# A change to a kernel

A Trainium2 kernel in Tile for eight cores. Each change is traced through the code before it is run; then its result is given, and at the end why.

## The inputs

From the reference program:

~~~python
kernel_name = 'mk_conv_seq_d2_conv_nchw1024_r2_ce673d'
~~~

The reference program's inputs, by name, type and shape, before any split over the cores:

~~~text
x: bfloat16 [32, 512, 14, 14]
L0_conv_w1: bfloat16 [128, 512, 1, 1]
L0_conv_b1: bfloat16 [128]
L0_conv_g1: bfloat16 [128]
L0_conv_be1: bfloat16 [128]
L0_conv_w2: bfloat16 [128, 128, 3, 3]
L0_conv_b2: bfloat16 [128]
L0_conv_g2: bfloat16 [128]
L0_conv_be2: bfloat16 [128]
L0_conv_w3: bfloat16 [512, 128, 1, 1]
L0_conv_b3: bfloat16 [512]
L0_conv_g3: bfloat16 [512]
L0_conv_be3: bfloat16 [512]
L0_conv_residual_scale: bfloat16 [1]
L1_conv_w1: bfloat16 [128, 512, 1, 1]
L1_conv_w2: bfloat16 [128, 128, 3, 3]
L1_conv_w3: bfloat16 [512, 128, 1, 1]
L1_conv_bias1b: bfloat16 [1]
L1_conv_bias2a: bfloat16 [1]
L1_conv_bias2b: bfloat16 [1]
L1_conv_bias3a: bfloat16 [1]
L1_conv_bias3b: bfloat16 [1]
L1_conv_rscale: bfloat16 [1]
L1_conv_rbias: bfloat16 [1]
~~~

## The kernel

This version passes the check below. Lines that stand in the diff are not repeated here, as marked.

~~~python
from contextlib import ExitStack
import numpy as np
import concourse.bass as bass
import concourse.tile as tile
from concourse import mybir
from concourse.libnrt import (
    PhysicalAddress,
    get_dma_mask_from_physical,
    logical_to_physical_core_id,
)
BF = mybir.dt.bfloat16
F32 = mybir.dt.float32
ACTF = mybir.ActivationFunctionType
ALU = mybir.AluOpType
AX = mybir.AxisListType
ET = mybir.EngineType
N_CORES = 8
IMGS = 4
HW = 196
NJ = 4
NPIX = 32 * HW
EPS = 1e-5
def input_shard_spec():
    return {"x": (("core_a", "core_b", "hbm"), None, None, None)}
def kernel(tc, ins, outs):
    nc = tc.nc
# ... lines 27 to 33 stand in the diff
            const[r, 128] = 1.0 / NPIX
            const[r, 129] = -1.0 / NPIX
# ... lines 36 to 75 stand in the diff
            )
        SC = [
            "L0_conv_residual_scale",
            "L1_conv_bias1b",
            "L1_conv_bias2a",
            "L1_conv_bias2b",
            "L1_conv_bias3a",
            "L1_conv_bias3b",
            "L1_conv_rscale",
            "L1_conv_rbias",
# ... lines 86 to 347 stand in the diff
                return phys, PhysicalAddress.from_phys(phys, node_id=arm.node_id_4)
            for arm in tc.SwitchCoreId([ET.Pool]):
                me = arm.logical % N_CORES
                p0, pa0 = rank_pa(arm, 0)
                if me == 0:
                    tot = sum(
                        get_dma_mask_from_physical(rank_pa(arm, r)[0], p0).bit_count()
                        for r in range(1, N_CORES)
# ... lines 356 to 362 stand in the diff
                    for n in range(IMGS):
# ... lines 364 to 370 stand in the diff
                        )
            pid = nc.sync.partition_id()
            with tc.If(pid == 0):
                for n in range(IMGS):
                    nc.sync.dma_start(
                        out=out[n].rearrange("(p j) h w -> p (j h w)", p=128),
                        in_=os_[n][:].rearrange("p j f -> p (j f)"),
                    )
                for n in range(IMGS):
                    for r in range(1, N_CORES):
                        nc.sync.dma_start(
                            out=out[4 * r + n].rearrange("(p j) h w -> p (j h w)", p=128),
                            in_=slots[:, 7 * n + r - 1, :],
                        )
~~~

## The check

Each version is built for the chip and then run in the instruction-level simulator with its race detector on. The run must end, and the outputs must be finite and agree with the reference within bounds. A version can fail by a data race, a semaphore race, a deadlock, NaN or inf, wrong values, a read of memory that it has not written, or a refusal by the build. The simulator fills memory that was never written with NaN and refuses most reads of bytes that still belong to an earlier tile. Tile gives a tile its slot at its first write; tiles of one tag take their slots in the order in which the code first writes them, while other ready work may be reordered; a deadlock over slots is found when the kernel is built. The race detector takes semaphore waits and drains, with what follows from them, as order. Queue order serves between TensorE's matmuls and transposes, except in the row-tile case below; on another engine it does not order a compute instruction's write after an earlier compute instruction's read, whatever the distance. It also counts as data races, when nothing orders them, two engines on one PSUM bank and 32-partition quadrant, reads included; two matmuls from different row tiles of one tiling mode into one bank and quadrant; and two Pool instructions in which different Q7 cores both read or both write the same 16 partitions, the cores being counted from each operand's start partition. A wait on an engine's compute instruction covers its earlier compute instructions. Most reads of SBUF or PSUM bytes last written under another tensor's name are refused, padding included.

## Change 1, to the kernel above

~~~diff
--- before.py
+++ after.py
@@ -27,7 +27,7 @@
     out = outs[0]
     x = ins["x"]
     GROUPS = [list(range(N_CORES))]
-    const = np.zeros((128, 132), np.float32)
+    const = np.zeros((128, 136), np.float32)
     const[:, :128] = np.eye(128)
     for r in range(16):
         if r % 2 == 0:
@@ -36,40 +36,65 @@
         else:
             const[r, 130] = 1.0 / NPIX
     const[16, 130] = 1.0
+    for r in range(32):
+        const[r, 131] = 1.0 / NPIX
+        const[r, 132 + r % 4] = 1.0 / NPIX
+    const[32, 132:136] = 1.0
     const_dram = nc.inline_tensor(const)
     with ExitStack() as ctx:
         sb = ctx.enter_context(tc.sbuf_pool(name="sb", bufs=1))
         ps = ctx.enter_context(tc.psum_pool(name="ps", bufs=1))
-        def acc(name):
-            return ps.tile([128, 512], F32, tag="acc", bufs=6, name=name)
-        xs = [sb.tile([128, NJ * HW], BF, name=f"x{n}") for n in range(IMGS)]
+        def bank(i, name, shape=(128, 512), dt=F32):
+            return ps.tile(list(shape), dt, tag=f"b{i}", bufs=1, name=name)
+        xs = [sb.tile([128, NJ, HW], BF, name=f"x{n}") for n in range(IMGS)]
         w1n = [sb.tile([128, 512], BF, name=f"w1n{l}") for l in range(2)]
         w2n = [sb.tile([128, 1152], BF, name=f"w2n{l}") for l in range(2)]
         w3n = [sb.tile([128, 512], BF, name=f"w3n{l}") for l in range(2)]
-        cst = sb.tile([128, 132], F32, name="cst")
+        cst = sb.tile([128, 136], F32, name="cst")
         identb = sb.tile([128, 128], BF, name="identb")
         gb = sb.tile([128, 12], BF, name="gb")
         gf = sb.tile([128, 12], F32, name="gf")
         scal = sb.tile([1, 8], BF, name="scal")
         ones = sb.tile([1, 128], BF, name="ones")
-        expo = sb.tile([128, 4], F32, name="expo")
-        recv = [
-            sb.tile([17, w], F32, name=f"recv{k}") for k, w in enumerate((128, 128, 512))
-        ]
+        junk = sb.tile([128, 512], BF, name="junk")
+        junkv = sb.tile([128, 512], BF, name="junkv")
+        recv = [sb.tile([17, 128], F32, name=f"recv{k}") for k in range(2)]
+        recvm = sb.tile([32, 128], F32, name="recvm")
+        recvq = sb.tile([33, 128], F32, name="recvq")
         slots = sb.tile([128, 28, NJ * HW], BF, name="slots")
         def col(name):
             return ins[name].rearrange("(p o) -> p o", o=1)
-        nc.sync.dma_start(out=w1n[0][:], in_=ins["L0_conv_w1"].rearrange("o i h w -> o (i h w)"))
-        for n in range(IMGS):
-            eng = nc.scalar if n < 2 else nc.sync
-            eng.dma_start(out=xs[n][:], in_=x[n].rearrange("(p j) h w -> p (j h w)", p=128))
+        def load_x(eng, n):
+            eng.dma_start(
+                out=xs[n][:].rearrange("p j f -> p (j f)"),
+                in_=x[n].rearrange("(p j) h w -> p (j h w)", p=128),
+            )
+        def load_w(eng, l, which):
+            if which == 3:
+                eng.dma_start(
+                    out=w3n[l][:],
+                    in_=ins[f"L{l}_conv_w3"].rearrange("(p j) i h w -> p (j i h w)", j=NJ),
+                )
+            else:
+                t = (w1n if which == 1 else w2n)[l]
+                eng.dma_start(
+                    out=t[:], in_=ins[f"L{l}_conv_w{which}"].rearrange("o i h w -> o (i h w)")
+                )
+        nc.gpsimd.memset(identb[:], 1.0)
+        nc.gpsimd.affine_select(
+            out=identb[:], in_=identb[:], compare_op=ALU.is_equal, fill=0.0, base=0,
+            pattern=[[-1, 128]], channel_multiplier=1,
+        )
+        load_w(nc.sync, 0, 1)
+        load_x(nc.scalar, 0)
+        load_x(nc.sync, 1)
+        load_x(nc.scalar, 2)
+        load_x(nc.sync, 3)
         nc.gpsimd.dma_start(out=cst[:], in_=const_dram[:, :])
-        nc.sync.dma_start(out=w2n[0][:], in_=ins["L0_conv_w2"].rearrange("o i h w -> o (i h w)"))
+        load_w(nc.sync, 0, 2)
+        load_w(nc.sync, 0, 3)
         for c, nm in enumerate(["L0_conv_g1", "L0_conv_be1", "L0_conv_g2", "L0_conv_be2"]):
             nc.sync.dma_start(out=gb[:, c : c + 1], in_=col(nm))
-        nc.sync.dma_start(
-            out=w3n[0][:], in_=ins["L0_conv_w3"].rearrange("(p j) i h w -> p (j i h w)", j=NJ)
-        )
         for c, nm in enumerate(["L0_conv_g3", "L0_conv_be3"]):
             nc.sync.dma_start(
                 out=gb[:, 4 + 4 * c : 8 + 4 * c], in_=ins[nm].rearrange("(p j) -> p j", j=NJ)
@@ -86,262 +111,406 @@
         ]
         for c, nm in enumerate(SC):
             nc.sync.dma_start(out=scal[:, c : c + 1], in_=col(nm))
-        nc.sync.dma_start(out=w1n[1][:], in_=ins["L1_conv_w1"].rearrange("o i h w -> o (i h w)"))
-        nc.sync.dma_start(out=w2n[1][:], in_=ins["L1_conv_w2"].rearrange("o i h w -> o (i h w)"))
-        nc.sync.dma_start(
-            out=w3n[1][:], in_=ins["L1_conv_w3"].rearrange("(p j) i h w -> p (j i h w)", j=NJ)
-        )
-        for k in range(3):
-            nc.vector.memset(recv[k][:], EPS)
-        nc.vector.memset(ones[:], 1.0)
-        nc.vector.memset(expo[:], -0.5)
-        nc.vector.tensor_copy(identb[:], cst[:, :128])
         a1p = [sb.tile([128, 16, 16], BF, name=f"a1p{n}") for n in range(IMGS)]
         c1p = [sb.tile([128, 16, 16], BF, name=f"c1p{n}") for n in range(IMGS)]
-        for t in a1p + c1p:
-            nc.gpsimd.memset(t[:], 0.0)
         w1t = [sb.tile([128, NJ, 128], BF, name=f"w1t{l}") for l in range(2)]
         w2t = [sb.tile([128, 9, 128], BF, name=f"w2t{l}") for l in range(2)]
         w3t = [sb.tile([128, NJ, 128], BF, name=f"w3t{l}") for l in range(2)]
-        def transposes(dst, views, eng):
-            nb = len(views)
-            pt = ps.tile([128, 8, 128], BF, tag="tr", bufs=1, name=f"tr{nc.next_id()}")
-            for i, v in enumerate(views):
-                nc.tensor.transpose(pt[:, i, :], v, identb[:])
-            if eng == "v":
-                nc.vector.tensor_copy(dst, pt[:, :nb, :])
-            else:
-                nc.scalar.copy(dst, pt[:, :nb, :])
-        def w1_views(l):
-            v = w1n[l][:].rearrange("o (p j) -> o j p", j=NJ)
-            return [v[:, j, :] for j in range(NJ)]
-        def w2_views(l):
-            v = w2n[l][:].rearrange("o (i t) -> o t i", t=9)
-            return [v[:, t, :] for t in range(9)]
-        def w3_views(l):
-            v = w3n[l][:].rearrange("p (j i) -> p j i", j=NJ)
-            return [v[:, j, :] for j in range(NJ)]
-        def prep_w(l, which):
-            if which == 1:
-                transposes(w1t[l][:], w1_views(l), "v")
-            elif which == 2:
-                vs = w2_views(l)
-                transposes(w2t[l][:, 0:5, :], vs[:5], "a")
-                transposes(w2t[l][:, 5:9, :], vs[5:], "v")
-            else:
-                transposes(w3t[l][:], w3_views(l), "a")
-        junk = sb.tile([128, 512], BF, name="junk")
-        junkv = sb.tile([128, 512], BF, name="junkv")
+        sc = sb.tile([128, 8], F32, name="sc")
+        sp = sb.tile([128, 2], F32, name="sp")
+        g3 = sb.tile([128, 8], F32, name="g3")
+        lb = sb.tile([128, 4], F32, name="lb")
+        qa = sb.tile([128, 4], F32, name="qa")
+        qb = sb.tile([128, 4], F32, name="qb")
+        tiny = sb.tile([128, 2], F32, name="tiny")
+        w1v = [w1n[l][:].rearrange("o (p j) -> o j p", j=NJ) for l in range(2)]
+        w2v = [w2n[l][:].rearrange("o (i t) -> o t i", t=9) for l in range(2)]
+        w3v = [w3n[l][:].rearrange("p (j i) -> p j i", j=NJ) for l in range(2)]
         with tc.collective(
             replica_groups=GROUPS,
-            shared_outs=[recv[0][0:16, :], recv[1][0:16, :], recv[2][0:16, :], slots[:]],
-            sems=3 + IMGS,
-        ) as cc:
-            def bn_params(k, rows, nb, gcol, bcol, scale, bias):
-                rsb = sb.tile([2, 128 * nb], F32, name=f"rsb{k}")
-                nc.vector.tensor_copy(rsb[:], rows[0:2, : 128 * nb])
+            shared_outs=[
+                recv[0][0:16, :], recv[1][0:16, :], recvm[:], recvq[0:32, :], slots[:],
+            ],
+            sems=4 + IMGS,
+        ) as cc, tc.manual_schedule(engines={ET.PE, ET.Activation, ET.DVE}):
+            nc.vector.memset(junk[:], 0.0)
+            for t in recv:
+                nc.vector.memset(t[:], EPS)
+            nc.vector.memset(recvq[:], EPS)
+            nc.vector.memset(ones[:], 1.0)
+            nc.vector.memset(qb[:], 0.0)
+            nc.vector.memset(tiny[:], 1.0)
+            for t in a1p + c1p:
+                nc.gpsimd.memset(t[:], 0.0)
+            nc.scalar.activation(tiny[:, 1:2], tiny[:, 0:1], ACTF.Exp)
+            def warm(p, k):
+                for _ in range(k):
+                    nc.tensor.matmul(
+                        p[:, :], lhsT=junk[:, :128], rhs=junk[:], start=True, stop=True
+                    )
+            def transp(b, views, dst, engs):
+                pt = bank(b, f"tr{nc.next_id()}", (128, 8, 128), BF)
+                for i, v in enumerate(views):
+                    nc.tensor.transpose(pt[:, i, :], v, identb[:])
+                nb = len(views)
+                if engs == "v":
+                    nc.vector.tensor_copy(dst, pt[:, :nb, :])
+                else:
+                    nc.scalar.copy(dst, pt[:, :nb, :])
+            def exchange(k, rows_ps, rsb, dst, np_):
+                nc.vector.tensor_copy(rsb[:], rows_ps)
                 inc = cc.remote_dma_broadcast_einops(
-                    recv[k][0:16, :], rsb[:], remote_sem=cc.sems[k], repeat="R p c -> S (R p) c"
-                )
+                    dst, rsb[:], remote_sem=cc.sems[k], repeat="R p c -> S (R p) c"
+                )
+                return inc
+            def bn_params(k, inc, gcol, bcol, red):
                 cc.wait_inc(cc.sems[k], inc, acquire=[recv[k][0:16, :]])
-                red = ps.tile([128, nb, 3], F32, tag="ar", bufs=1, name=f"red{k}")
-                for j in range(nb):
-                    nc.tensor.matmul(
-                        red[:, j, :],
-                        lhsT=recv[k][:, j * 128 : (j + 1) * 128],
-                        rhs=cst[0:17, 128:131],
-                        start=True,
-                        stop=True,
-                    )
-                st = sb.tile([128, nb, 3], F32, name=f"st{k}")
-                nc.vector.tensor_copy(st[:], red[:])
-                m, nm, q = st[:, :, 0], st[:, :, 1], st[:, :, 2]
-                v = sb.tile([128, nb], F32, name=f"v{k}")
-                rstd = sb.tile([128, nb], F32, name=f"rstd{k}")
-                nc.vector.tensor_tensor(out=v[:], in0=m, in1=nm, op=ALU.mult)
-                nc.vector.tensor_tensor(out=v[:], in0=v[:], in1=q, op=ALU.add)
-                nc.gpsimd.tensor_tensor(out=rstd[:], in0=v[:], in1=expo[:, 0:nb], op=ALU.pow)
-                nc.vector.tensor_tensor(out=scale[:], in0=rstd[:], in1=gcol, op=ALU.mult)
-                nc.vector.tensor_tensor(out=bias[:], in0=scale[:], in1=nm, op=ALU.mult)
-                nc.vector.tensor_tensor(out=bias[:], in0=bias[:], in1=bcol, op=ALU.add)
-            prep_w(0, 1)
-            y1 = []
+                nc.tensor.matmul(
+                    red[:, 0:3], lhsT=recv[k][:], rhs=cst[0:17, 128:131], start=True, stop=True
+                )
+                pr = sb.tile([128, 8], F32, name=f"pr{k}")
+                v, nmg, r, s, b, l = (pr[:, i : i + 1] for i in range(6))
+                nc.vector.tensor_scalar(
+                    out=v, in0=red[:, 0:1], scalar1=red[:, 1:2], scalar2=red[:, 2:3],
+                    op0=ALU.mult, op1=ALU.add,
+                )
+                nc.vector.tensor_tensor(out=nmg, in0=red[:, 1:2], in1=gcol, op=ALU.mult)
+                nc.scalar.activation(l, v, ACTF.Ln)
+                nc.scalar.activation(r, l, ACTF.Exp, scale=-0.5)
+                nc.vector.tensor_tensor(out=s, in0=r, in1=gcol, op=ALU.mult)
+                nc.vector.tensor_scalar(
+                    out=b, in0=r, scalar1=nmg, scalar2=bcol, op0=ALU.mult, op1=ALU.add
+                )
+                return s, b
+            def sq_sum(p, st, n):
+                nc.vector.reduce_sum(out=st[:, 0, n : n + 1], in_=p[:, :HW], axis=AX.X)
+                nc.scalar.activation(
+                    junkv[:, :HW], p[:, :HW], ACTF.Square, accum_out=st[:, 1, n : n + 1]
+                )
+            def rows_of(rows, st):
+                for n in range(IMGS):
+                    nc.tensor.matmul(
+                        rows[0:2, :128], lhsT=st[:, :, n], rhs=cst[:, :128],
+                        start=n == 0, stop=n == IMGS - 1,
+                    )
+            y1 = [bank(n, f"y1_{n}") for n in range(IMGS)]
+            warm(y1[3], 4)
+            transp(6, [w1v[0][:, j, :] for j in (0, 1)], w1t[0][:, 0:2, :], "v")
+            transp(5, [w1v[0][:, j, :] for j in (2, 3)], w1t[0][:, 2:4, :], "a")
             st1 = sb.tile([128, 2, IMGS], F32, name="st1")
+            rows1 = bank(7, "rows1")
             for n in range(IMGS):
-                p = acc(f"y1_{n}")
-                y1.append(p)
                 for j in range(NJ):
                     nc.tensor.matmul(
-                        p[:, :HW],
-                        lhsT=w1t[0][:, j, :],
-                        rhs=xs[n][:, j * HW : (j + 1) * HW],
-                        start=j == 0,
-                        stop=j == NJ - 1,
-                    )
-                nc.vector.reduce_sum(out=st1[:, 0, n:n+1], in_=p[:, :HW], axis=AX.X)
-                nc.scalar.activation(
-                    junk[:, :HW], p[:, :HW], ACTF.Square, accum_out=st1[:, 1, n:n+1]
-                )
-            rows = ps.tile([2, 512], F32, tag="ar", bufs=1, name="rows1")
+                        y1[n][:, :HW], lhsT=w1t[0][:, j, :], rhs=xs[n][:, j, :],
+                        start=j == 0, stop=j == NJ - 1,
+                    )
+                if n < IMGS - 1:
+                    warm(y1[3], 1)
+                sq_sum(y1[n], st1, n)
+            tr = bank(6, "trw2a", (128, 8, 128), BF)
+            tr2 = bank(5, "trw2b", (128, 8, 128), BF)
+            for t in range(5):
+                nc.tensor.transpose(tr[:, t, :], w2v[0][:, t, :], identb[:])
+            rows_of(rows1, st1)
+            rsb1 = sb.tile([2, 128], F32, name="rsb1")
+            inc = exchange(0, rows1[0:2, :128], rsb1, recv[0][0:16, :], 2)
+            for t in range(5, 9):
+                nc.tensor.transpose(tr2[:, t - 5, :], w2v[0][:, t, :], identb[:])
+            nc.scalar.copy(w2t[0][:, 0:5, :], tr[:, 0:5, :])
+            nc.vector.tensor_copy(w2t[0][:, 5:9, :], tr2[:, 0:4, :])
+            tr3 = bank(4, "trw3", (128, 8, 128), BF)
+            for j in range(NJ):
+                nc.tensor.transpose(tr3[:, j, :], w3v[0][:, j, :], identb[:])
+            nc.vector.tensor_copy(gf[:], gb[:])
+            nc.scalar.copy(w3t[0][:], tr3[:, 0:4, :])
+            wb = bank(6, "warm1")
+            warm(wb, 5)
+            red1 = bank(7, "red1")
+            s1, b1 = bn_params(0, inc, gf[:, 0:1], gf[:, 1:2], red1)
+            for w in (1, 2, 3):
+                t = {1: w1n, 2: w2n, 3: w3n}[w][1]
+                nc.gpsimd.tensor_copy(t[0:1, 0:1], b1[0:1, :])
+                load_w(nc.sync, 1, w)
+            def norm_relu(eng, dst, src, s, b, tmp, accum=None):
+                if eng == "a":
+                    nc.scalar.activation(dst, src, ACTF.Relu, bias=b, scale=s, accum_out=accum)
+                else:
+                    nc.vector.tensor_scalar(
+                        out=tmp, in0=src, scalar1=s, scalar2=b, op0=ALU.mult, op1=ALU.add
+                    )
+            def img(ap):
+                return ap.rearrange("p (h w) -> p h w", h=14)
             for n in range(IMGS):
-                nc.tensor.matmul(
-                    rows[:, :128], lhsT=st1[:, :, n], rhs=cst[:, :128],
-                    start=n == 0, stop=n == IMGS - 1,
-                )
-            nc.vector.tensor_copy(gf[:], gb[:])
-            s1 = sb.tile([128, 1], F32, name="s1")
-            b1 = sb.tile([128, 1], F32, name="b1")
-            bn_params(0, rows, 1, gf[:, 0:1], gf[:, 1:2], s1, b1)
-            prep_w(0, 2)
-            y2 = []
-            st2 = sb.tile([128, IMGS, 2], F32, name="st2")
+                src = y1[n][:, :HW]
+                if n % 2 == 0:
+                    nc.scalar.activation(
+                        a1p[n][:, 1:15, 1:15], img(src), ACTF.Relu, bias=b1, scale=s1
+                    )
+                else:
+                    tmp = sb.tile([128, HW], F32, name=f"t1_{n}")
+                    nc.vector.tensor_scalar(
+                        out=tmp[:], in0=src, scalar1=s1, scalar2=b1, op0=ALU.mult, op1=ALU.add
+                    )
+                    nc.vector.tensor_scalar(
+                        out=a1p[n][:, 1:15, 1:15], in0=img(tmp[:]), scalar1=0.0, scalar2=None,
+                        op0=ALU.max,
+                    )
+            st2 = sb.tile([128, 2, IMGS], F32, name="st2")
+            y2 = [bank(b, f"y2_{n}") for n, b in enumerate((4, 5, 0, 1))]
+            rows2 = bank(7, "rows2")
             for n in range(IMGS):
-                nc.scalar.activation(
-                    a1p[n][:, 1:15, 1:15],
-                    y1[n][:, :HW].rearrange("p (h w) -> p h w", h=14),
-                    ACTF.Relu, bias=b1[:], scale=s1[:],
-                )
-            for n in range(IMGS):
-                p = acc(f"y2_{n}")
-                y2.append(p)
                 for t in range(9):
                     dy, dx = divmod(t, 3)
                     nc.tensor.matmul(
-                        p[:, :HW],
-                        lhsT=w2t[0][:, t, :],
+                        y2[n][:, :HW], lhsT=w2t[0][:, t, :],
                         rhs=a1p[n][:, dy : dy + 14, dx : dx + 14],
-                        start=t == 0,
-                        stop=t == 8,
-                    )
-                nc.vector.reduce_sum(out=st2[:, n, 0:1], in_=p[:, :HW], axis=AX.X)
-                nc.scalar.activation(
-                    junk[:, :HW], p[:, :HW], ACTF.Square, accum_out=st2[:, n, 1:2]
-                )
-            rows = ps.tile([2, 512], F32, tag="ar", bufs=1, name="rows2")
-            for n in range(IMGS):
-                nc.tensor.matmul(
-                    rows[:, :128], lhsT=st2[:, n, :], rhs=cst[:, :128],
-                    start=n == 0, stop=n == IMGS - 1,
-                )
-            s2 = sb.tile([128, 1], F32, name="s2")
-            b2 = sb.tile([128, 1], F32, name="b2")
-            bn_params(1, rows, 1, gf[:, 2:3], gf[:, 3:4], s2, b2)
-            prep_w(0, 3)
-            prep_w(1, 1)
-            a2 = sb.tile([128, IMGS, HW], BF, name="a2")
-            for n in range(IMGS):
-                nc.scalar.activation(a2[:, n, :], y2[n][:, :HW], ACTF.Relu, bias=b2[:], scale=s2[:])
-            st3 = sb.tile([128, NJ, 2, 2], F32, name="st3")
-            for c in range(2):
-                for j in range(NJ):
-                    p = acc(f"y3_{c}_{j}")
-                    nc.tensor.matmul(
-                        p[:, : 2 * HW], lhsT=w3t[0][:, j, :], rhs=a2[:, 2 * c : 2 * c + 2, :],
-                        start=True, stop=True,
-                    )
-                    nc.vector.reduce_sum(out=st3[:, j, c, 0:1], in_=p[:, : 2 * HW], axis=AX.X)
-                    nc.scalar.activation(
-                        junk[:, : 2 * HW], p[:, : 2 * HW], ACTF.Square,
-                        accum_out=st3[:, j, c, 1:2],
-                    )
-            rows = ps.tile([2, 512], F32, tag="ar", bufs=1, name="rows3")
+                        start=t == 0, stop=t == 8,
+                    )
+                sq_sum(y2[n], st2, n)
+                if n == 1:
+                    scp = bank(6, "scp", (128, 8))
+                    nc.tensor.matmul(scp[:], lhsT=ones[:], rhs=scal[:], start=True, stop=True)
+                    nc.vector.tensor_copy(sc[:], scp[:])
+            tr = bank(6, "trw1", (128, 8, 128), BF)
             for j in range(NJ):
-                for c in range(2):
-                    nc.tensor.matmul(
-                        rows[:, j * 128 : (j + 1) * 128], lhsT=st3[:, j, c, :], rhs=cst[:, :128],
-                        start=c == 0, stop=c == 1,
-                    )
-            scp = ps.tile([128, 8], F32, tag="tr", bufs=1, name="scp")
-            nc.tensor.matmul(scp[:], lhsT=ones[:], rhs=scal[:], start=True, stop=True)
-            sc = sb.tile([128, 8], F32, name="sc")
-            nc.vector.tensor_copy(sc[:], scp[:])
-            sp = sb.tile([128, 2], F32, name="sp")
+                nc.tensor.transpose(tr[:, j, :], w1v[1][:, j, :], identb[:])
+            rows_of(rows2, st2)
+            rsb2 = sb.tile([2, 128], F32, name="rsb2")
+            inc = exchange(1, rows2[0:2, :128], rsb2, recv[1][0:16, :], 2)
+            nc.vector.tensor_copy(w1t[1][:], tr[:, 0:4, :])
+            tr = bank(2, "trw2c", (128, 8, 128), BF)
+            tr2 = bank(3, "trw2d", (128, 8, 128), BF)
+            for t in range(5):
+                nc.tensor.transpose(tr[:, t, :], w2v[1][:, t, :], identb[:])
+            for t in range(5, 9):
+                nc.tensor.transpose(tr2[:, t - 5, :], w2v[1][:, t, :], identb[:])
             nc.scalar.activation(sp[:, 0:1], sc[:, 0:1], ACTF.Abs)
             nc.scalar.activation(sp[:, 0:1], sp[:, 0:1], ACTF.Exp, scale=-1.0)
             nc.scalar.activation(sp[:, 0:1], sp[:, 0:1], ACTF.Ln, bias=1.0)
+            nc.scalar.copy(w2t[1][:, 0:5, :], tr[:, 0:5, :])
+            nc.vector.tensor_copy(w2t[1][:, 5:9, :], tr2[:, 0:4, :])
             nc.vector.tensor_scalar(
                 out=sp[:, 1:2], in0=sc[:, 0:1], scalar1=0.0, scalar2=sp[:, 0:1],
                 op0=ALU.max, op1=ALU.add,
             )
-            g3 = sb.tile([128, 8], F32, name="g3")
             nc.vector.tensor_scalar(
                 out=g3[:], in0=gf[:, 4:12], scalar1=sp[:, 1:2], scalar2=None, op0=ALU.mult
             )
-            lb = sb.tile([128, 3], F32, name="lb")
-            nc.vector.tensor_tensor(out=lb[:, 0:1], in0=sc[:, 1:2], in1=sc[:, 2:3], op=ALU.add)
-            nc.vector.tensor_tensor(out=lb[:, 1:2], in0=sc[:, 3:4], in1=sc[:, 4:5], op=ALU.add)
+            wb = bank(6, "warm2")
+            warm(wb, 5)
+            red2 = bank(7, "red2")
+            s2, b2 = bn_params(1, inc, gf[:, 2:3], gf[:, 3:4], red2)
+            xb = [sb.tile([128, 2, HW], F32, name=f"xb{n}") for n in range(IMGS)]
+            for n in range(IMGS):
+                for j in range(2):
+                    nc.gpsimd.tensor_scalar(
+                        out=xb[n][:, j, :], in0=xs[n][:, j, :], scalar1=g3[:, 4 + j : 5 + j],
+                        scalar2=None, op0=ALU.add,
+                    )
+            a2 = sb.tile([128, IMGS, HW], BF, name="a2")
+            asum = sb.tile([128, IMGS], F32, name="asum")
+            zer = sb.tile([128, HW], BF, name="zer")
+            nc.gpsimd.memset(zer[:], 0.0)
+            def act2(n, eng):
+                src = y2[n][:, :HW]
+                if eng == "a":
+                    nc.scalar.activation(
+                        a2[:, n, :], src, ACTF.Relu, bias=b2, scale=s2,
+                        accum_out=asum[:, n : n + 1],
+                    )
+                else:
+                    tmp = sb.tile([128, HW], F32, name=f"t2_{n}")
+                    nc.vector.tensor_scalar(
+                        out=tmp[:], in0=src, scalar1=s2, scalar2=b2, op0=ALU.mult, op1=ALU.add
+                    )
+                    nc.vector.scalar_tensor_tensor(
+                        out=a2[:, n, :], in0=tmp[:], scalar=0.0, in1=zer[:], op0=ALU.max,
+                        op1=ALU.add, accum_out=asum[:, n : n + 1],
+                    )
+            act2(2, "a")
+            act2(3, "v")
+            act2(0, "a")
+            act2(1, "v")
+            y3b = {(1, 0): 2, (1, 1): 3, (1, 2): 6, (1, 3): 0, (0, 0): 1, (0, 1): 4, (0, 2): 5, (0, 3): 0}
+            bn = sb.tile([128, 2, 4, 3], F32, name="bn")
+            rowm = bank(7, "rowm")
+            rsm = sb.tile([4, 128], F32, name="rsm")
+            for c in (1, 0):
+                for j in (0, 2, 1, 3):
+                    p = bank(y3b[c, j], f"y3_{c}_{j}")
+                    nc.tensor.matmul(
+                        p[:, : 2 * HW], lhsT=w3t[0][:, j, :], rhs=a2[:, 2 * c : 2 * c + 2, :],
+                        start=True, stop=True,
+                    )
+                    if j < 2:
+                        nc.vector.bn_stats(out=bn[:, j, 2 * c : 2 * c + 2, :], in_=p[:, : 2 * HW])
+                    else:
+                        dst = qa if c == 1 else qb
+                        nc.scalar.activation(
+                            junkv[:, : 2 * HW], p[:, : 2 * HW], ACTF.Square,
+                            accum_out=dst[:, j : j + 1],
+                        )
+                if c == 1:
+                    nc.tensor.matmul(
+                        rowm[0:4, :128], lhsT=asum[:], rhs=cst[:, :128], start=True, stop=True
+                    )
+                    incm = exchange(2, rowm[0:4, :128], rsm, recvm[:], 4)
+            nc.vector.scalar_tensor_tensor(
+                out=bn[:, :, :, 0], in0=bn[:, :, :, 1], scalar=float(HW), in1=bn[:, :, :, 1],
+                op0=ALU.mult, op1=ALU.mult,
+            )
+            nc.vector.tensor_reduce(
+                out=qa[:, 0:2], in_=bn[:, :, :, 0::2], axis=AX.XY, op=ALU.add
+            )
+            rowq = bank(7, "rowq")
+            nc.tensor.matmul(rowq[0:4, :128], lhsT=qa[:], rhs=cst[:, :128], start=True, stop=False)
+            nc.tensor.matmul(rowq[0:4, :128], lhsT=qb[:], rhs=cst[:, :128], start=False, stop=True)
+            rsq = sb.tile([4, 128], F32, name="rsq")
+            incq = exchange(3, rowq[0:4, :128], rsq, recvq[0:32, :], 4)
+            cc.wait_inc(cc.sems[2], incm, acquire=[recvm[:]])
+            ma = bank(2, "ma")
+            nc.tensor.matmul(ma[:, 0:1], lhsT=recvm[:], rhs=cst[0:32, 131:132], start=True, stop=True)
+            mf = sb.tile([128, 4], F32, name="mf")
+            mh = sb.tile([128, 3], BF, name="mh")
+            nc.vector.tensor_copy(mf[:, 0:1], ma[:, 0:1])
+            nc.vector.tensor_copy(mh[:, 0:1], mf[:, 0:1])
+            a2c = sb.tile([128, IMGS, HW], BF, name="a2c")
             nc.vector.tensor_scalar(
-                out=lb[:, 2:3], in0=sc[:, 5:6], scalar1=sc[:, 6:7], scalar2=sc[:, 7:8],
-                op0=ALU.mult, op1=ALU.add,
-            )
+                out=a2c[:, 0, :], in0=a2[:, 0, :], scalar1=mf[:, 0:1], scalar2=None, op0=ALU.subtract
+            )
+            nc.vector.tensor_tensor(out=mf[:, 1:2], in0=mf[:, 0:1], in1=mh[:, 0:1], op=ALU.subtract)
+            nc.vector.tensor_copy(mh[:, 1:2], mf[:, 1:2])
+            nc.vector.tensor_tensor(out=mf[:, 2:3], in0=mf[:, 1:2], in1=mh[:, 1:2], op=ALU.subtract)
+            nc.vector.tensor_copy(mh[:, 2:3], mf[:, 2:3])
+            SET = [(0, 3, 6, 7), (1, 4, 5, 2)]
+            y3c = {}
+            def Y(n):
+                for h in range(2):
+                    p = bank(SET[n % 2][h], f"y3c_{n}_{h}")
+                    y3c[n, h] = p
+                    for jj in range(2):
+                        nc.tensor.matmul(
+                            p[:, jj * HW : (jj + 1) * HW], lhsT=w3t[0][:, 2 * h + jj, :],
+                            rhs=a2c[:, n, :], start=True, stop=True,
+                        )
+            Y(0)
+            m3p = bank(2, "m3p")
+            for j in range(NJ):
+                nc.tensor.matmul(
+                    m3p[:, 3 * j : 3 * j + 3], lhsT=w3t[0][:, j, :], rhs=mh[:], start=True, stop=True
+                )
+            nm3 = sb.tile([128, NJ], F32, name="nm3")
+            msq = sb.tile([128, NJ], F32, name="msq")
+            nc.vector.tensor_reduce(
+                out=nm3[:], in_=m3p[:, 0:12].rearrange("p (j k) -> p j k", k=3), axis=AX.X, op=ALU.add
+            )
+            nc.vector.tensor_tensor(out=msq[:], in0=nm3[:], in1=nm3[:], op=ALU.mult)
+            nc.vector.tensor_scalar(
+                out=a2c[:, 1:4, :], in0=a2[:, 1:4, :], scalar1=mf[:, 0:1], scalar2=None,
+                op0=ALU.subtract,
+            )
+            tr = bank(5, "trw3b", (128, 8, 128), BF)
+            for j in range(NJ):
+                nc.tensor.transpose(tr[:, j, :], w3v[1][:, j, :], identb[:])
+            nc.scalar.copy(w3t[1][:], tr[:, 0:4, :])
+            nc.gpsimd.tensor_tensor(out=lb[:, 0:1], in0=sc[:, 1:2], in1=sc[:, 2:3], op=ALU.add)
+            nc.gpsimd.tensor_tensor(out=lb[:, 1:2], in0=sc[:, 3:4], in1=sc[:, 4:5], op=ALU.add)
+            nc.gpsimd.tensor_tensor(out=lb[:, 2:3], in0=sc[:, 5:6], in1=sc[:, 6:7], op=ALU.mult)
+            nc.gpsimd.tensor_tensor(out=lb[:, 2:3], in0=lb[:, 2:3], in1=sc[:, 7:8], op=ALU.add)
+            wb = bank(4, "warm3")
+            warm(wb, 4)
+            cc.wait_inc(cc.sems[3], incq, acquire=[recvq[0:32, :]])
+            red3 = bank(7, "red3")
+            nc.tensor.matmul(
+                red3[:, 0:4], lhsT=recvq[:], rhs=cst[0:33, 132:136], start=True, stop=True
+            )
+            v3 = sb.tile([128, NJ], F32, name="v3")
+            l3 = sb.tile([128, NJ], F32, name="l3")
+            r3 = sb.tile([128, NJ], F32, name="r3")
             s3 = sb.tile([128, NJ], F32, name="s3")
-            b3 = sb.tile([128, NJ], F32, name="b3")
-            bn_params(2, rows, NJ, g3[:, 0:4], g3[:, 4:8], s3, b3)
-            prep_w(1, 2)
-            prep_w(1, 3)
-            os_ = []
-            for n in range(IMGS):
-                x1 = sb.tile([128, NJ, HW], BF, tag="x1r", bufs=2, name=f"x1_{n}")
-                tmp = sb.tile([128, NJ, HW], F32, tag="tmp", bufs=2, name=f"tmp_{n}")
+            nc.vector.tensor_tensor(out=v3[:], in0=red3[:, 0:4], in1=msq[:], op=ALU.subtract)
+            nc.scalar.activation(l3[:], v3[:], ACTF.Ln)
+            nc.scalar.activation(r3[:], l3[:], ACTF.Exp, scale=-0.5)
+            nc.vector.tensor_tensor(out=s3[:], in0=r3[:], in1=g3[:, 0:4], op=ALU.mult)
+            x1 = [sb.tile([128, NJ, HW], BF, name=f"x1_{n}") for n in range(IMGS)]
+            c2 = [sb.tile([128, HW], BF, name=f"c2_{n}") for n in range(IMGS)]
+            os_ = [sb.tile([128, NJ, HW], BF, name=f"o{n}") for n in range(IMGS)]
+            c1b, c2b, c3b = {}, {}, {}
+            def X(n):
+                t01 = sb.tile([128, 2, HW], F32, tag="t01", bufs=2, name=f"t01_{n}")
+                t23 = sb.tile([128, 2, HW], BF, tag="t23", bufs=2, name=f"t23_{n}")
+                u23 = sb.tile([128, 2, HW], BF, tag="u23", bufs=2, name=f"u23_{n}")
+                for jj in range(2):
+                    v = slice(jj * HW, (jj + 1) * HW)
+                    nc.vector.scalar_tensor_tensor(
+                        out=t01[:, jj, :], in0=y3c[n, 0][:, v], scalar=s3[:, jj : jj + 1],
+                        in1=xb[n][:, jj, :], op0=ALU.mult, op1=ALU.add,
+                    )
+                    nc.scalar.activation(
+                        t23[:, jj, :], y3c[n, 1][:, v], ACTF.Identity,
+                        bias=g3[:, 6 + jj : 7 + jj], scale=s3[:, 2 + jj : 3 + jj],
+                    )
+                nc.scalar.activation(x1[n][:, 0:2, :], t01[:], ACTF.Relu)
+                nc.vector.tensor_tensor(out=u23[:], in0=t23[:], in1=xs[n][:, 2:4, :], op=ALU.add)
+                nc.vector.tensor_scalar(
+                    out=x1[n][:, 2:4, :], in0=u23[:], scalar1=0.0, scalar2=None, op0=ALU.max
+                )
+            def C1(n):
+                p = bank(SET[n % 2][0], f"c1_{n}")
+                c1b[n] = p
+                for j in range(NJ):
+                    nc.tensor.matmul(
+                        p[:, :HW], lhsT=w1t[1][:, j, :], rhs=x1[n][:, j, :],
+                        start=j == 0, stop=j == NJ - 1,
+                    )
+            def EV1(n):
+                nc.scalar.activation(
+                    c1p[n][:, 1:15, 1:15], img(c1b[n][:, :HW]), ACTF.Identity, bias=lb[:, 0:1]
+                )
+            def ID(n):
                 for h in range(2):
-                    p = acc(f"z3_{n}_{h}")
-                    for jj in range(2):
-                        j = 2 * h + jj
-                        pv = p[:, jj * HW : (jj + 1) * HW]
-                        nc.tensor.matmul(
-                            pv, lhsT=w3t[0][:, j, :], rhs=a2[:, n, :], start=True, stop=True
-                        )
-                    for jj in range(2):
-                        j = 2 * h + jj
-                        pv = p[:, jj * HW : (jj + 1) * HW]
-                        nc.vector.scalar_tensor_tensor(
-                            out=tmp[:, j, :], in0=pv, scalar=s3[:, j : j + 1],
-                            in1=xs[n][:, j * HW : (j + 1) * HW], op0=ALU.mult, op1=ALU.add,
-                        )
-                        nc.scalar.activation(
-                            x1[:, j, :], tmp[:, j, :], ACTF.Relu, bias=b3[:, j : j + 1]
-                        )
-                p = acc(f"c1_{n}")
-                for j in range(NJ):
-                    nc.tensor.matmul(
-                        p[:, :HW], lhsT=w1t[1][:, j, :], rhs=x1[:, j, :],
-                        start=j == 0, stop=j == NJ - 1,
-                    )
-                nc.scalar.activation(
-                    c1p[n][:, 1:15, 1:15], p[:, :HW].rearrange("p (h w) -> p h w", h=14),
-                    ACTF.Identity, bias=lb[:, 0:1],
-                )
-                p = acc(f"c2_{n}")
+                    p = bank(SET[n % 2][2 + h], f"c3_{n}_{h}")
+                    c3b[n, h] = p
+                    nc.tensor.matmul(
+                        p[:, : 2 * HW], lhsT=identb[:], rhs=x1[n][:, 2 * h : 2 * h + 2, :],
+                        start=True, stop=False,
+                    )
+            def C2(n):
+                p = bank(SET[n % 2][1], f"c2b_{n}")
+                c2b[n] = p
                 for t in range(9):
                     dy, dx = divmod(t, 3)
                     nc.tensor.matmul(
-                        p[:, :HW], lhsT=w2t[1][:, t, :],
-                        rhs=c1p[n][:, dy : dy + 14, dx : dx + 14],
+                        p[:, :HW], lhsT=w2t[1][:, t, :], rhs=c1p[n][:, dy : dy + 14, dx : dx + 14],
                         start=t == 0, stop=t == 8,
                     )
-                c2 = sb.tile([128, HW], BF, tag="c2", bufs=2, name=f"c2s_{n}")
+            def EV2(n):
                 nc.vector.tensor_scalar(
-                    out=c2[:], in0=p[:, :HW], scalar1=lb[:, 1:2], scalar2=None, op0=ALU.add
-                )
-                o = sb.tile([128, NJ, HW], BF, name=f"o{n}")
-                os_.append(o)
-                tmo = sb.tile([128, NJ, HW], F32, tag="tmo", bufs=2, name=f"tmo_{n}")
+                    out=c2[n][:], in0=c2b[n][:, :HW], scalar1=lb[:, 1:2], scalar2=sc[:, 6:7],
+                    op0=ALU.add, op1=ALU.mult,
+                )
+            def C3(n):
                 for h in range(2):
-                    p = acc(f"c3_{n}_{h}")
                     for jj in range(2):
-                        j = 2 * h + jj
                         nc.tensor.matmul(
-                            p[:, jj * HW : (jj + 1) * HW], lhsT=w3t[1][:, j, :], rhs=c2[:],
-                            start=True, stop=True,
+                            c3b[n, h][:, jj * HW : (jj + 1) * HW], lhsT=w3t[1][:, 2 * h + jj, :],
+                            rhs=c2[n][:], start=False, stop=True,
                         )
-                    sl = slice(2 * h, 2 * h + 2)
-                    nc.vector.scalar_tensor_tensor(
-                        out=tmo[:, sl, :], in0=p[:, : 2 * HW], scalar=sc[:, 6:7],
-                        in1=x1[:, sl, :], op0=ALU.mult, op1=ALU.add,
-                    )
-                    nc.scalar.activation(
-                        o[:, sl, :], tmo[:, sl, :], ACTF.Relu, bias=lb[:, 2:3]
-                    )
+            def OUT(n):
+                nc.scalar.activation(
+                    os_[n][:, 0:2, :], c3b[n, 0][:, : 2 * HW].rearrange("p (j f) -> p j f", j=2),
+                    ACTF.Relu, bias=lb[:, 2:3],
+                )
+                nc.vector.tensor_scalar(
+                    out=os_[n][:, 2:4, :],
+                    in0=c3b[n, 1][:, : 2 * HW].rearrange("p (j f) -> p j f", j=2),
+                    scalar1=lb[:, 2:3], scalar2=0.0, op0=ALU.add, op1=ALU.max,
+                )
+            X(0); C1(0); Y(1); ID(0); EV1(0); X(1); C2(0); C1(1); ID(1); EV2(0); C3(0); OUT(0)
+            EV1(1); Y(2); C2(1); X(2); EV2(1); C1(2); ID(2); C3(1); OUT(1)
+            EV1(2); Y(3); C2(2); X(3); EV2(2); C1(3); ID(3); C3(2); OUT(2)
+            EV1(3); C2(3); EV2(3); C3(3); OUT(3)
             def rank_pa(arm, r):
                 base = arm.logical - arm.logical % N_CORES
                 phys = logical_to_physical_core_id(base + r, arm.node_id_4, trn_type="TRN2")
@@ -356,7 +525,7 @@
                     )
                     for n in range(IMGS):
                         cc.wait_inc(
-                            cc.sems[3 + n], tot, acquire=[slots[:, 7 * n : 7 * n + 7, :]]
+                            cc.sems[4 + n], tot, acquire=[slots[:, 7 * n : 7 * n + 7, :]]
                         )
                 else:
                     mask = get_dma_mask_from_physical(arm.pa.phys, p0)
@@ -364,7 +533,7 @@
                         cc.remote_dma(
                             slots[:, 7 * n + me - 1, :],
                             os_[n][:].rearrange("p j f -> p (j f)"),
-                            remote_sem=cc.sems[3 + n],
+                            remote_sem=cc.sems[4 + n],
                             pid=pa0.pnc,
                             routing_id=pa0.rid,
                             dma_engine_mask=mask,
~~~

### Trace

1. The diff, hunk by hunk.
- `const`/`cst` grow from 132 to 136 columns, with columns 131 and 132:136 newly filled.
- Tag `acc` (6 slots), `tr` and `ar` become eight one-slot tags `b0`..`b7`.
- `identb` comes from a Pool memset and `affine_select`. `recv[2]` becomes `recvm` [32,128] and `recvq` [33,128].
- Memsets move inside `tc.collective`, which now sits with `tc.manual_schedule` for PE, Activation and DVE. `sems` goes from 3+4 to 4+4.
- BN1 and BN2 use Ln/Exp instead of `pow`. Layer 1 weights load after `b1`.
- BN3 uses a centred `a2c`, `bn_stats`, `qa`/`qb`, and exchanges 2 and 3.
- The tail becomes Y/X/C1/EV1/ID/C2/EV2/C3/OUT. The output semaphore index becomes `4 + n`.

2. Constants. `const[r, 132 + r % 4] = 1.0 / NPIX` for r in 0..31, and `const[32, 132:136] = 1.0`. Received rows are `(R p)` with p=4, so row 4R+j carries block j and r%4=j. For r=0, 5 and 31 the columns are 132, 133 and 135. Row 32 of `recvq` holds EPS, so `red3` is E[y²]+EPS for each block. Column 131 sums all 32 rows of `recvm`, giving the mean of `a2`. NPIX is 32·196, which matches 8 cores of 4 images.

3. BN1/BN2. `rows_of` transposes `st[:, :, n]` [128,2] against the identity and adds over n=0..3, with start at 0 and stop at 3. Row 0 is the sum and row 1 the square sum. `red` gives m, -m, q+EPS. The instruction `in0=red[:, 0:1], scalar1=red[:, 1:2], scalar2=red[:, 2:3]` has one tensor input from PSUM. The Trainium skill's PSUM page says pointer scalars do not count against that limit. The result is -m²+q+EPS, then exp(-0.5 ln v). s = r·g and b = r·(-m·g)+beta. `gf` is copied from `gb` before `bn_params`; the values are right.

4. Banks, as a slot deadlock question: does any bank's next tile get its first write before the old tile's last reader in code order?
- b0: y1_0, y2_2, y3_1_3, y3_0_3, y3c_0_0, c1_0, y3c_2_0, c1_2. y1_0 is read by the `a1p[0]` activation before y2_2. y2_2 is read by `act2(2, "a")` before y3_1_3.
- b1: y1_1, y2_3, y3_0_0, y3c_1_0, c1_1, y3c_3_0, c1_3. `EV1(1)` precedes `Y(3)`.
- b2: y1_2, trw2c, y3_1_0, ma, m3p, c3_1_1, c3_3_1. `mf[:, 0:1]` reads ma before the m3p matmuls.
- b3: y1_3, trw2d, y3_1_1, y3c_0_1, c2b_0, y3c_2_1, c2b_2. `EV2(0)` precedes `Y(2)`.
- b4: trw3, y2_0, y3_0_1, warm3, y3c_1_1, c2b_1, y3c_3_1, c2b_3.
- b5: the first transpose tile, trw2b, y2_1, y3_0_2, trw3b, c3_1_0, c3_3_0.
- b6: the transpose tile, trw2a, warm1, scp, trw1, warm2, y3_1_2, c3_0_0, c3_2_0.
- b7: rows1, red1, rows2, red2, rowm, rowq, red3, c3_0_1, c3_2_1. `v3` reads red3 before `ID(0)`.
Every old reader stands before the new first write, so neither the fixed engine order nor the slots close a cycle.

5. Tail trips. n=0: X(0) drains b0/b3, C1(0) takes b0, ID(0) takes b6/b7, C2(0) takes b3. n=2: Y(2) takes b0/b3 after EV1(0) and EV2(0), and ID(2) takes b6/b7 after OUT(0). n=3: ID(3) takes b5/b2 after OUT(1). `t01_2` reuses the slot of `t01_0`, whose Relu read is in X(0). All follow code order.

6. Accumulation across ID and C3. The identity matmul with `start=True, stop=False` covers 392 columns, and C3 adds with `start=False` on 0:196 and 196:392. Does another start clear the bits between? c3_0 lives in b6/b7 while Y/C1/C2 use b0, b1, b3 and b4; zero regions are per bank. On the chip each column gets x1 + W3·c2. `rowq` also runs start then non-start, in bank 7, with nothing between.

7. BN3 sums. `bn_stats` writes 2×3 entries into `bn[:, j, 2c:2c+2, :]`; 392 elements split in two give 196 each. `float(HW)` times mean² plus the third entry gives the square sum. The `0::2` reduce over [2,4,2] along XY leaves [128,2]. `qa` columns 2, 3 come from c=1, and `qb` columns 2, 3 from c=0 with 0, 1 memset to 0. The skill does not give the instruction's layout; the code is consistent with count, mean and M2 for each half.

8. Centring. `mh` holds three bf16 pieces of `mf`. `m3p` is their product with W3 in 12 disjoint columns, each closed by its own matmul. v3 = E[y²]+EPS-(W3·m)². y3c is W3·(a2-m), so the affine needs only s3 and beta: `xb` carries beta for j=0,1 and the `t23` bias for j=2,3. `a2c[:, 0]` is written before Y(0), and 1:4 before Y(1).

9. Layer 1. EV2 gives (c2+lb1)·rscale, linear through W3; `lb[:, 2:3]` is sc5·sc6+sc7, as before. The layer 1 weight tiles get a one-element Pool write, then a full DMA over it, ordered as a write after a write. The views are read only later.

10. Legality. Pool's compute touches SBUF only, among it `identb`, `xb`, `zer` and `lb`. `c3b` and `red3` reads have one PSUM tensor each. SBUF inputs start at partition 0, so the quadrant hang condition is absent. Matmuls of K=17, 32, 33 all start in row 0.

11. Shared receivers. `shared_outs` includes `recv[k][0:16]` and `recvq[0:32]`, while `nc.vector.memset(t[:], EPS)` and the `recvq` memset now follow entry into `tc.collective`. Can a peer's broadcast land beside the memset? This depends on whether the ready signal leaves at entry or with the first remote transfer. The memsets are traced ahead of every `remote_dma_broadcast_einops`. The printed lines do not show where the signal sits, and the skill does not say. This remains the open place. `recvm` needs no memset: its 32 rows are all delivered before `cc.wait_inc(cc.sems[2], incm, ...)`.

12. Semaphores. Exchanges use 0, 1, 2 and 3; outputs use 4..7. Total 8 matches `sems=4 + IMGS`. Each has one wait after all its increments.

13. Weighing. Values, bank slots and semaphores close. The riskiest new access is the memset of the shared receive rows after entry. What supports it is that the memsets precede the first `exchange` call in the code, with the ready signal's place not printed. If the signal leaves at entry, the failure would be a data race. The forecast is a pass, with that reservation.

Verdict before the run: it passes the check (chance of passing: 62 in 100).

### Result

The version failed with a data race.

~~~text
concourse.bass_interp.WorkerRaceCondition: Worker process crashed during simulation: 1 (exit code 1), 2 (exit code 1), 3 (exit code 1), 4 (exit code 1), 6 (exit code 1), 7 (exit code 1), 8 (exit code 1)
Worker 1 raised bass_rust.RaceCondition: Multi-core race on recv0_119: prior op issued by core 0, current op issued by core 4 (detected on core 0)
WRITE(recv0_119) without proper synchronization with prior op WRITE(recv0_119) which is core 0 DVE instruction #2, but this WRITE is only synchronized with core 0 DVE instructions through #0.
Prior Instruction I-175 : DVE Memset wait:S[DMAHOSTGEN0_88]>=16 out=[dt.float32@recv0_119_set:[[128, 17], [1, 128]]] mode=Const constant=925353388  layer=timed_kernel
Current Instruction I-250 :  PL RemoteDMABroadcastHostgenTriggerAnt wait:S[monotonic_255]>=R[Pool_monotonic_255_cnt] out=[dt.float32@recv0_119_set:[[128, 16], [1, 128]]] in=[dt.float32@rsb1_248_set:[[128, 2], [1, 128]]] contiguous_bytes=512 remote_sem=101 remote_sem_name=collective_0_88 local_sem_update=SyncUpdate(sync_type='semaphore', id=130, ant_name='DMAHOSTGEN1_88', update_mode='sem-add-imm', update_value=16, update_reg=None) src_stride_d=0 src_stride_i=262144 src_stride_j=0 dst_stride_s=524288 dst_stride_i=262144 dst_stride_j=0 dim_i=2 dim_j=1 dst_shared=False cce=0 cce_dtype=0 replica_g [cut]
Prior Instruction Traceback:
File "kernel.py", line 138, in kernel
nc.vector.memset(t[:], EPS)
Current Instruction Traceback:
File "kernel.py", line 217, in kernel
inc = exchange(0, rows1[0:2, :128], rsb1, recv[0][0:16, :], 2)
File "kernel.py", line 162, in exchange
inc = cc.remote_dma_broadcast_einops(
~~~

## Why change 1 failed

Another version passed the same check. Against the failing version:

~~~diff
--- before.py
+++ after.py
@@ -80,6 +80,9 @@
                 eng.dma_start(
                     out=t[:], in_=ins[f"L{l}_conv_w{which}"].rearrange("o i h w -> o (i h w)")
                 )
+        for t in recv:
+            nc.vector.memset(t[:], EPS)
+        nc.vector.memset(recvq[:], EPS)
         nc.gpsimd.memset(identb[:], 1.0)
         nc.gpsimd.affine_select(
             out=identb[:], in_=identb[:], compare_op=ALU.is_equal, fill=0.0, base=0,
@@ -134,9 +137,6 @@
             sems=4 + IMGS,
         ) as cc, tc.manual_schedule(engines={ET.PE, ET.Activation, ET.DVE}):
             nc.vector.memset(junk[:], 0.0)
-            for t in recv:
-                nc.vector.memset(t[:], EPS)
-            nc.vector.memset(recvq[:], EPS)
             nc.vector.memset(ones[:], 1.0)
             nc.vector.memset(qb[:], 0.0)
             nc.vector.memset(tiny[:], 1.0)
@@ -495,7 +495,7 @@
                     for jj in range(2):
                         nc.tensor.matmul(
                             c3b[n, h][:, jj * HW : (jj + 1) * HW], lhsT=w3t[1][:, 2 * h + jj, :],
-                            rhs=c2[n][:], start=False, stop=True,
+                            rhs=c2[n][:], start=False, stop=jj == 1,
                         )
             def OUT(n):
                 nc.scalar.activation(
~~~

The message names two writes of `recv0_119`: core 0's DVE Memset I-175, from `nc.vector.memset(t[:], EPS)`, and core 4's I-250, the broadcast issued by `exchange(0, rows1[0:2, :128], rsb1, recv[0][0:16, :], 2)`. The broadcasts of the eight cores write rows 0 to 15 of core 0's tile, core 4's two of them, while the memset fills all 17. The sender is ordered after core 0's DVE instructions only through #0, and the memset is #2. `nc.vector.memset(junk[:], 0.0)` stands first in the block and the `recv[0]` memset second. The change moved the receiver memsets inside `with tc.collective(...)`. What core 0 tells its peers at entry evidently covers only earlier work on the buffers in `shared_outs`. The rule comes from the message, with the placement supporting it.

The memsets of `recv[1]` and `recvq` moved too, but the code orders them before the peers' writes. They precede core 0's `tensor_copy` into `rsb1` on DVE, core 0's first broadcast reads `rsb1`, and each peer's exchanges 1 and 3 use results computed after its wait for all the counts of exchange 0. Only exchange 0 has no such earlier exchange before it. The repair puts all of them ahead of the collective, so the peers' permission to write follows them, which cures the order. `stop=jj == 1` has no bearing on the race.

If the memset did land second, the statistics would be overwritten by EPS. But it is the second DVE operation in the block, and the peer must first load images, transpose and run its first convolution. On a chip the memset would likely be over before the broadcast if the cores start together, but nothing makes the peer wait for it.

The trace in hindsight. Step 11 found the right place and asked the right question, then left it open. Step 13 passed the version because "the memsets precede the first `exchange` call in the code". That is order on one core; the writer here is another core, and nothing on the printed path makes core 4 wait for core 0's memset. The old code already suggested the answer: `nc.vector.memset(recv[k][:], EPS)` stood before `tc.collective`, and the buffers were handed over in `shared_outs` at entry. No printed line between the memsets and the first exchange tells the peers that they are done.

Step 12 says each semaphore "has one wait after all its increments". `cc.wait_inc` runs nothing by default; it makes later users of the `acquire=` buffers on this core wait, and core 0's does not hold core 4's first broadcast either.

Step 4 lists `y3_1_3` and `y3_0_3` correctly in b0, but its last line claims safety for all banks after showing the readers of only some.

To carry over. When a change moves a local write of a buffer listed in `shared_outs` into the collective block, look for an order that reaches the remote writer, since program order on the receiving core supplies none.
